# Two hypergraph convolutions with layer norms and a doubled residual

A Trainium2 kernel in raw Bass, and a series of changes to it. Each change is traced through the code, then its result is given.

The kernel processes N graphs as a software pipeline: `run` calls `slot(m, j)` for graph 2m + j on every engine, and each slot also prepares the next two graphs and finishes earlier ones. SyncE loads and stores, TensorE does the transposes and matmuls in PSUM, ScalarE takes most high F32R parts and the activations, VectorE takes most low parts, the statistics and the scalings, and GpSimd builds further products in SBUF. Per-graph inputs and outputs use two buffers chosen by `j % 2`, while PSUM is cut into fixed banks (`zr`, `ys`, `aps`, `qs`, `ts`) most of which several stages share. One-time setup splits W1, folds gamma, centring and beta into W2, and takes edge weights from row 0 of `adj`. Order across engines, and between most dependent instructions of one engine, comes from counting semaphores, with thresholds `ones_`, `tiles` and `loads` in the slots and constants in the setup.

## The inputs

The reference program's inputs, by name, type and shape:

~~~text
x: float32 [32, 256, 256]
adj: float32 [32, 256, 256]
L0_gnn_W1: float32 [512, 256]
L0_gnn_b1: float32 [512]
L0_gnn_gamma: float32 [512]
L0_gnn_beta: float32 [512]
L0_gnn_W2: float32 [256, 512]
L0_gnn_b2: float32 [256]
~~~

## The kernel

This version passes the check below.

~~~python
from contextlib import ExitStack
import concourse.bass as bass
from concourse import mybir
ALU = mybir.AluOpType
ACT = mybir.ActivationFunctionType
F32 = mybir.dt.float32
F32R = mybir.dt.float32r
BF16 = mybir.dt.bfloat16
AX_X = mybir.AxisListType.X
P = 128
EPS = 1e-5
SUMS = 32
TINY = 1.1754944e-38
def hypergraph_resnorm_kernel(nc, x, adj, W1, b1, gamma, beta, W2, b2, out):
    N, C, DI = x.shape
    DH = W1.shape[0]
    DO = W2.shape[0]
    CT, ET, DT, HT_, OT = C // P, C // P, DI // P, DH // P, DO // P
    assert C == 2 * P and DI == DO == 2 * P and DH == 4 * P and N % 2 == 0 and N >= 12
    x_rows = x.rearrange("n (p t) d -> n p t d", t=CT)
    adj_rows = adj.rearrange("n (p t) e -> n p t e", t=CT)
    out_rows = out.rearrange("n (p t) d -> n p t d", t=CT)
    with ExitStack() as ctx:
        def sb(name, shape, dt=F32):
            return ctx.enter_context(nc.sbuf_tensor(name, shape, dt))
        def bank(name, shape):
            return ctx.enter_context(nc.psum_tensor(name, shape, F32))
        def sem(name):
            return ctx.enter_context(nc.semaphore(name))
        ident = sb("ident", [P, P])
        ident_b = sb("ident_b", [P, P], BF16)
        ones = sb("ones", [P, P])
        eps = sb("eps", [P, 1])
        w1_in = sb("w1_in", [P, HT_, DI])
        w2_in = sb("w2_in", [P, OT, DH])
        gamma_all = sb("gamma_all", [P, DH])
        beta_all = sb("beta_all", [P, DH])
        wrow_in = sb("wrow_in", [N, C])
        b1_all = sb("b1_all", [P, DH])
        b2_all = sb("b2_all", [P, DO])
        edge_w = sb("edge_w", [P, ET, N, 2], F32R)
        w1_hi = sb("w1_hi", [P, DT, DH], F32R)
        w1_lo = sb("w1_lo", [P, DT, DH], F32R)
        w2_g = sb("w2_g", [P, OT, DH])
        w2_part = sb("w2_part", [P, OT, DH // SUMS])
        w2_sum = sb("w2_sum", [P, OT])
        w2_shift = sb("w2_shift", [P, OT])
        w2_c = sb("w2_c", [P, OT, DH])
        w2_b = sb("w2_b", [P, OT, DH])
        beta_col = sb("beta_col", [P, OT])
        beta_rep = sb("beta_rep", [P, OT, P])
        w2_hi = sb("w2_hi", [P, HT_, DO], F32R)
        w2_lo = sb("w2_lo", [P, HT_, DO], F32R)
        beta_w2 = sb("beta_w2", [P, DO])
        x_in = [sb(f"x_in{j}", [P, CT, DI]) for j in range(2)]
        adj_in = [sb(f"adj_in{j}", [P, CT, C]) for j in range(2)]
        res = [sb(f"res{j}", [P, CT, DO]) for j in range(2)]
        t_sb = [sb(f"t_sb{j}", [P, CT, DO]) for j in range(2)]
        out_sb = [sb(f"out_sb{j}", [P, CT, DO]) for j in range(2)]
        a_hi = [sb(f"a_hi{j}", [P, CT, C], F32R) for j in range(2)]
        a_lo = [sb(f"a_lo{j}", [P, CT, C], F32R) for j in range(2)]
        node_inv = [sb(f"node_inv{j}", [P, CT]) for j in range(2)]
        h = sb("h", [P, CT, C], BF16)
        ht = sb("ht", [P, ET, C], F32R)
        edge_n = sb("edge_n", [P, ET])
        edge_n1 = sb("edge_n1", [P, ET])
        edge_inv = sb("edge_inv", [P, ET])
        edge_inv_hi = sb("edge_inv_hi", [P, ET], F32R)
        edge_inv_lo = sb("edge_inv_lo", [P, ET])
        hb_hi = sb("hb_hi", [P, ET, C + 2], F32R)
        hb_lo = sb("hb_lo", [P, ET, C], F32R)
        node_w = sb("node_w", [P, CT])
        node_w1 = sb("node_w1", [P, CT])
        node_r = sb("node_r", [P, CT])
        x_hi = sb("x_hi", [P, CT, DI], F32R)
        x_lo = sb("x_lo", [P, CT, DI], F32R)
        x2 = sb("x2", [P, CT, DO])
        p_hi = sb("p_hi", [P, DT, C], F32R)
        p_lo = sb("p_lo", [P, DT, C], F32R)
        v = sb("v", [P, CT, DH])
        r = sb("r", [P, CT, DH])
        st = sb("st", [P, 2 * CT, 6])
        mv = sb("mv", [P, 2 * CT, 2])
        sd = sb("sd", [P, 2 * CT])
        sd_inv = sb("sd_inv", [P, 2 * CT])
        newton_a = sb("newton_a", [P, 2 * CT])
        newton_b = sb("newton_b", [P, 2 * CT])
        rstd = sb("rstd", [P, 2 * CT])
        shift = sb("shift", [P, CT])
        spare = sb("spare", [P, 3])
        r_hi = sb("r_hi", [P, HT_, C], F32R)
        r_lo = sb("r_lo", [P, HT_, C], F32R)
        y = sb("y", [P, CT, DO])
        y_hi = sb("y_hi", [P, CT, DO], F32R)
        y_lo = sb("y_lo", [P, CT, DO], F32R)
        zr = [bank(f"zr{k}", [P, 512]) for k in range(2)]
        ys = [bank(f"ys{t}", [P, 512]) for t in range(2)]
        aps = bank("aps", [P, CT, 512])
        qs = bank("qs", [P, 512])
        ts = ctx.enter_context(nc.psum_tensor("ts", [P, 1024], BF16))
        z_ps = zr
        r_ps = [b[:, :].rearrange("p (k c) -> p k c", k=2) for b in zr]
        y_ps = [b[:, 0:DO] for b in ys]
        a_ps = aps[:, :, 0:C]
        d_ps = aps[:, :, C:C + 2]
        p_ps = aps[:, 0, :].rearrange("p (k c) -> p k c", k=DT)
        q_ps = qs[:, :].rearrange("p (t o) -> p t o", t=CT)
        t_ps = ts[:, 0:ET * C].rearrange("p (k c) -> p k c", k=ET)
        w1_ps = zr
        w2_ps = [b[:, :].rearrange("p (k o) -> p k o", k=2) for b in ys]
        wcol_ps = qs[:, DO:DO + ET * N].rearrange("p (k n) -> p k n", k=ET)
        beta_ps = qs[:, 0:DO]
        s_wrow = sem("s_edge_weights_loaded")
        s_w1 = sem("s_w1_loaded")
        s_w2 = sem("s_w2_loaded")
        s_gamma = sem("s_gamma_loaded")
        s_beta = sem("s_beta_loaded")
        s_b1 = sem("s_b1_loaded")
        s_b2 = sem("s_b2_loaded")
        s_zeroed = sem("s_zeroed")
        s_ones = sem("s_ones_made")
        s_const = sem("s_const_made")
        s_root = sem("s_root_taken")
        s_ewT = sem("s_edge_w_transposed")
        s_ewh = sem("s_edge_w_hi")
        s_ewl = sem("s_edge_w_lo")
        s_w1T = sem("s_w1_transposed")
        s_w1h = sem("s_w1_hi")
        s_w1l = sem("s_w1_lo")
        s_w2g = sem("s_w2_gamma")
        s_w2s = sem("s_w2_sums")
        s_w2m = sem("s_w2_means")
        s_w2c = sem("s_w2_centred")
        s_w2T = sem("s_w2_transposed")
        s_w2h = sem("s_w2_hi")
        s_w2l = sem("s_w2_lo")
        s_w2b = sem("s_w2_beta")
        s_bsum = sem("s_beta_sums")
        s_brep = sem("s_beta_rep")
        s_bT = sem("s_beta_w2_spread")
        s_bw2 = sem("s_beta_w2")
        x_loaded = [sem(f"x_loaded{j}") for j in range(2)]
        adj_loaded = [sem(f"adj_loaded{j}") for j in range(2)]
        out_stored = [sem(f"out_stored{j}") for j in range(2)]
        h_done = sem("h_done")
        edge_w_done = sem("edge_w_done")
        T_done = sem("T_done")
        A_tile = sem("A_tile")
        P_done = sem("P_done")
        Z_tile = sem("Z_tile")
        R_half = sem("R_half")
        Y_tile = sem("Y_tile")
        Q_done = sem("Q_done")
        ht_tile = sem("ht_tile")
        edge_n1_done = sem("edge_n1_done")
        edge_inv_done = sem("edge_inv_done")
        edge_hi_done = sem("edge_hi_done")
        edge_lo_done = sem("edge_lo_done")
        hb_hi_done = sem("hb_hi_done")
        hb_lo_done = sem("hb_lo_done")
        a_hi_tile = sem("a_hi_tile")
        a_lo_tile = sem("a_lo_tile")
        node_w_tile = sem("node_w_tile")
        node_w1_done = sem("node_w1_done")
        node_r_done = sem("node_r_done")
        node_inv_done = sem("node_inv_done")
        x_hi_done = sem("x_hi_done")
        x_lo_done = sem("x_lo_done")
        x2_done = sem("x2_done")
        res_done = sem("res_done")
        p_hi_done = sem("p_hi_done")
        p_lo_done = sem("p_lo_done")
        v_tile = sem("v_tile")
        r_tile = sem("r_tile")
        st1_tile = sem("st1_tile")
        r_hi_tile = sem("r_hi_tile")
        r_lo_tile = sem("r_lo_tile")
        y_tile = sem("y_tile")
        y_hi_tile = sem("y_hi_tile")
        y_lo_tile = sem("y_lo_tile")
        t_tile = sem("t_tile")
        st2_tile = sem("st2_tile")
        mv_done = sem("mv_done")
        sd_done = sem("sd_done")
        sd_inv_done = sem("sd_inv_done")
        newton_a_done = sem("newton_a_done")
        newton_b_done = sem("newton_b_done")
        rstd_done = sem("rstd_done")
        shift_done = sem("shift_done")
        out_tile = sem("out_tile")
        def known(m, j):
            return not isinstance(m, int) or 0 <= 2 * m + j < N
        def ones_(m, j):
            return 2 * m + (j + 1)
        def tiles(m, j, t):
            return 4 * m + (2 * j + t + 1)
        def loads(m, j):
            return 16 * m + 16 * (j // 2 + 1)
        def wait(eng, s, value):
            if not isinstance(value, int) or value > 0:
                eng.wait_ge(s, value)
        def run(eng, slot, setup=None, ahead=2):
            slot(-1, 0)
            if setup:
                setup()
            slot(-1, 1)
            for m in range(2):
                slot(m, 0)
                slot(m, 1)
            whole = (N - ahead) // 2
            with eng.Fori(2, whole) as m:
                slot(m, 0)
                slot(m, 1)
            for m in range(whole, N // 2):
                slot(m, 0)
                slot(m, 1)
            slot(N // 2, 0)
            slot(N // 2, 1)
        block = ctx.enter_context(nc.Block())
        @block.sync
        def _(sp):
            def load_x(m, j):
                if known(m, j):
                    sp.dma_start(x_in[j % 2][:, :, :], x_rows[2 * m + j]).then_inc(x_loaded[j % 2], 16)
            def load_adj(m, j):
                if known(m, j):
                    sp.dma_start(adj_in[j % 2][:, :, :], adj_rows[2 * m + j]).then_inc(adj_loaded[j % 2], 16)
            def rows(a):
                return a.rearrange("(a d) -> a d", a=1).broadcast_to([P, a.shape[0]])
            load_adj(0, 0)
            sp.dma_start(wrow_in[:, :], adj[:, 0, :]).then_inc(s_wrow, 16)
            load_x(0, 0)
            sp.dma_start(w1_in[:, :, :], W1.rearrange("(k p) d -> p k d", p=P)).then_inc(s_w1, 16)
            sp.dma_start(w2_in[:, :, :], W2.rearrange("(k p) h -> p k h", p=P)).then_inc(s_w2, 16)
            sp.dma_start(gamma_all[:, :], rows(gamma)).then_inc(s_gamma, 16)
            load_adj(0, 1)
            sp.dma_start(b2_all[:, :], rows(b2)).then_inc(s_b2, 16)
            sp.dma_start(b1_all[:, :], rows(b1)).then_inc(s_b1, 16)
            sp.dma_start(beta_all[:, :], rows(beta)).then_inc(s_beta, 16)
            load_x(0, 1)
            def slot(m, j):
                if known(m, j + 4) and known(m, j + 2):
                    wait(sp, h_done, ones_(m, j + 2))
                    load_adj(m, j + 4)
                if known(m, j + 3) and known(m, j + 1):
                    wait(sp, x_hi_done, ones_(m, j + 1))
                    wait(sp, x_lo_done, ones_(m, j + 1))
                    wait(sp, x2_done, ones_(m, j + 1))
                    load_x(m, j + 3)
                if known(m, j - 2):
                    wait(sp, out_tile, tiles(m, j - 2, 1))
                    sp.dma_start(out_rows[2 * m + (j - 2)], out_sb[j % 2][:, :, :]) \
                      .then_inc(out_stored[j % 2], 16)
            run(sp, slot, ahead=4)
            sp.wait_ge(out_stored[0], 16 * (N // 2))
            sp.wait_ge(out_stored[1], 16 * (N // 2))
        @block.tensor
        def _(pe):
            def transpose_h(m, j):
                wait(pe, h_done, ones_(m, j))
                wait(pe, ht_tile, tiles(m, j - 1, 1))
                for t in range(CT):
                    for k in range(ET):
                        ins = pe.transpose(t_ps[:, k, t * P:(t + 1) * P], h[:, t, k * P:(k + 1) * P],
                                           ident_b[:, :])
                ins.then_inc(T_done, 1)
            def build_a(m, j):
                wait(pe, hb_hi_done, ones_(m, j))
                wait(pe, hb_lo_done, ones_(m, j))
                wait(pe, edge_w_done, ones_(m, j))
                wait(pe, p_lo_done, ones_(m, j - 1))
                wait(pe, node_w_tile, tiles(m, j - 1, 1))
                for t in range(CT):
                    at = slice(t * P, (t + 1) * P)
                    for k in range(ET):
                        pe.matmul(aps[:, t, 0:C + 2], ht[:, k, at], hb_hi[:, k, :], start=(k == 0),
                                  stop=False)
                        ins = pe.matmul(a_ps[:, t, :], ht[:, k, at], hb_lo[:, k, :], start=False,
                                        stop=(k == ET - 1))
                    ins.then_inc(A_tile, 1)
            def aggregate_x(m, j):
                wait(pe, x_hi_done, ones_(m, j))
                wait(pe, x_lo_done, ones_(m, j))
                wait(pe, a_hi_tile, tiles(m, j, 1))
                wait(pe, a_lo_tile, tiles(m, j, 0))
                wait(pe, node_w_tile, tiles(m, j, 0))
                n = j % 2
                for k in range(DT):
                    at = slice(k * P, (k + 1) * P)
                    for t in range(CT):
                        for xx in (x_hi, x_lo):
                            pe.matmul(p_ps[:, k, :], xx[:, t, at], a_hi[n][:, t, :],
                                      start=(t == 0 and xx is x_hi), stop=False)
                    for t in range(CT):
                        if k == 0 and t == 1:
                            wait(pe, a_lo_tile, tiles(m, j, 1))
                        ins = pe.matmul(p_ps[:, k, :], x_hi[:, t, at], a_lo[n][:, t, :], start=False,
                                        stop=(t == CT - 1))
                ins.then_inc(P_done, 1)
            def hidden(m, j):
                wait(pe, p_hi_done, ones_(m, j))
                wait(pe, r_lo_tile, tiles(m, j - 1, 1))
                for t in range(CT):
                    at = slice(t * P, (t + 1) * P)
                    for k in range(DT):
                        for w in (w1_hi, w1_lo):
                            pe.matmul(z_ps[t][:, :], p_hi[:, k, at], w[:, k, :],
                                      start=(k == 0 and w is w1_hi), stop=False)
                    if t == 0:
                        wait(pe, p_lo_done, ones_(m, j))
                    for k in range(DT):
                        ins = pe.matmul(z_ps[t][:, :], p_lo[:, k, at], w1_hi[:, k, :], start=False,
                                        stop=(k == DT - 1))
                    ins.then_inc(Z_tile, 1)
            def transpose_r(m, j):
                wait(pe, v_tile, tiles(m, j, 1))
                for t in range(CT):
                    wait(pe, r_tile, tiles(m, j, t))
                    for k in range(HT_):
                        ins = pe.transpose(r_ps[k // 2][:, k % 2, t * P:(t + 1) * P],
                                           r[:, t, k * P:(k + 1) * P], ident[:, :])
                        if t == CT - 1 and k % 2:
                            ins.then_inc(R_half, 1)
            def project(m, j, t):
                wait(pe, y_tile, tiles(m, j - 1, t))
                at = slice(t * P, (t + 1) * P)
                for k in range(HT_):
                    if t == 0 and k % 2 == 0:
                        wait(pe, r_hi_tile, tiles(m, j, k // 2))
                    for w in (w2_hi, w2_lo):
                        pe.matmul(y_ps[t], r_hi[:, k, at], w[:, k, :],
                                  start=(k == 0 and w is w2_hi), stop=False)
                for k in range(HT_):
                    if t == 0 and k % 2 == 0:
                        wait(pe, r_lo_tile, tiles(m, j, k // 2))
                    ins = pe.matmul(y_ps[t], r_lo[:, k, at], w2_hi[:, k, :], start=False,
                                    stop=(k == HT_ - 1))
                ins.then_inc(Y_tile, 1)
            def aggregate_y(m, j):
                wait(pe, t_tile, tiles(m, j - 1, 1))
                wait(pe, y_hi_tile, tiles(m, j, 1))
                n = j % 2
                for t in range(CT):
                    at = slice(t * P, (t + 1) * P)
                    for k in range(CT):
                        for a in (a_hi, a_lo):
                            pe.matmul(q_ps[:, t, :], a[n][:, k, at], y_hi[:, k, :],
                                      start=(k == 0 and a is a_hi), stop=False)
                    if t == 0:
                        wait(pe, y_lo_tile, tiles(m, j, 1))
                    for k in range(CT):
                        ins = pe.matmul(q_ps[:, t, :], a_hi[n][:, k, at], y_lo[:, k, :], start=False,
                                        stop=(k == CT - 1))
                ins.then_inc(Q_done, 1)
            def warm_up(times):
                for _ in range(times):
                    pe.transpose(y_ps[0][:, 0:P], ident[:, :], ident[:, :])
            def setup():
                pe.wait_ge(s_wrow, 16)
                for k in range(ET):
                    ins = pe.transpose(wcol_ps[:, k, :], wrow_in[:, k * P:(k + 1) * P], ident[0:N, 0:N])
                ins.then_inc(s_ewT, 1)
                warm_up(4)
                pe.wait_ge(s_w1, 16)
                for d in range(DT):
                    for k in range(HT_):
                        ins = pe.transpose(w1_ps[d][:, k * P:(k + 1) * P], w1_in[:, k, d * P:(d + 1) * P],
                                           ident[:, :])
                    ins.then_inc(s_w1T, 1)
                pe.wait_ge(s_ewl, 1)
            def setup_w2():
                pe.wait_ge(s_w2c, OT)
                for k in range(HT_):
                    for o in range(OT):
                        ins = pe.transpose(w2_ps[k // 2][:, k % 2, o * P:(o + 1) * P],
                                           w2_c[:, o, k * P:(k + 1) * P], ident[:, :])
                    if k % 2:
                        ins.then_inc(s_w2T, 1)
            def setup_beta():
                pe.wait_ge(s_brep, OT)
                for o in range(OT):
                    ins = pe.transpose(beta_ps[:, o * P:(o + 1) * P], beta_rep[:, o, :], ident[:, :])
                ins.then_inc(s_bT, 1)
            def slot(m, j):
                if known(m, j):
                    if isinstance(m, int) and 2 * m + j == 0:
                        pe.wait_ge(s_w1h, DT)
                        pe.wait_ge(s_w1l, DT)
                    hidden(m, j)
                if isinstance(m, int) and 2 * m + j == 0:
                    setup_w2()
                if known(m, j - 1):
                    if isinstance(m, int) and 2 * m + j == 1:
                        pe.wait_ge(s_bw2, 1)
                    aggregate_y(m, j - 1)
                if known(m, j + 1):
                    build_a(m, j + 1)
                if known(m, j):
                    transpose_r(m, j)
                if known(m, j + 2):
                    transpose_h(m, j + 2)
                if known(m, j + 1):
                    aggregate_x(m, j + 1)
                if isinstance(m, int) and 2 * m + j == 0:
                    setup_beta()
                if isinstance(m, int) and 2 * m + j == 0:
                    pe.wait_ge(s_w2h, 2)
                    pe.wait_ge(s_w2l, 2)
                if known(m, j):
                    project(m, j, 0)
                if known(m, j):
                    project(m, j, 1)
            pe.wait_ge(s_const, 3)
            warm_up(9)
            run(pe, slot, setup)
        @block.vector
        def _(dve):
            def setup():
                dve.wait_ge(s_ewT, 1)
                dve.tensor_copy(edge_w[:, :, :, 0], wcol_ps).then_inc(s_ewh, 1)
                dve.wait_ge(s_ewh, 1)
                dve.tensor_tensor(edge_w[:, :, :, 1], wcol_ps, edge_w[:, :, :, 0].bitcast(F32),
                                  ALU.subtract).then_inc(s_ewl, 1)
                edge_weight(0, 0)
                for d in range(DT):
                    dve.wait_ge(s_w1h, d + 1)
                    dve.tensor_tensor(w1_lo[:, d, :], w1_ps[d][:, :], w1_hi[:, d, :].bitcast(F32),
                                      ALU.subtract).then_inc(s_w1l, 1)
            def setup_w2_sums():
                dve.wait_ge(s_w2g, OT)
                dve.tensor_reduce(w2_part[:, :, :], w2_g[:, :, :].rearrange("p o (a b) -> p o a b", b=SUMS),
                                  AX_X, ALU.add).then_inc(s_w2s, 1)
            def setup_w2_centre():
                dve.wait_ge(s_w2s, 1)
                dve.tensor_reduce(w2_sum[:, :], w2_part[:, :, :], AX_X, ALU.add).then_inc(s_w2s, 1)
                dve.wait_ge(s_w2s, 2)
                dve.tensor_scalar(w2_shift[:, :], w2_sum[:, :], -1.0 / DH, None, ALU.mult).then_inc(s_w2m, 1)
                dve.wait_ge(s_w2m, 1)
                for o in range(OT):
                    dve.tensor_scalar(w2_c[:, o, :], w2_g[:, o, :], w2_shift[:, o:o + 1], None,
                                      ALU.add).then_inc(s_w2c, 1)
            def setup_w2():
                for k in range(2):
                    dve.wait_ge(s_w2h, k + 1)
                    dve.tensor_tensor(w2_lo[:, 2 * k:2 * k + 2, :], w2_ps[k],
                                      w2_hi[:, 2 * k:2 * k + 2, :].bitcast(F32),
                                      ALU.subtract).then_inc(s_w2l, 1)
            def setup_beta_row():
                dve.wait_ge(s_bT, 1)
                dve.tensor_copy(beta_w2[:, :], beta_ps).then_inc(s_bw2, 1)
            def conv1_out(m, j, t):
                if t == 0:
                    wait(dve, node_inv_done, ones_(m, j))
                    wait(dve, R_half, tiles(m, j - 1, 1))
                    if isinstance(m, int) and 2 * m + j == 0:
                        dve.wait_ge(s_b1, 16)
                wait(dve, r_tile, tiles(m, j - 1, t))
                wait(dve, Z_tile, tiles(m, j, t))
                dve.scalar_tensor_tensor(v[:, t, :], z_ps[t][:, :], node_inv[j % 2][:, t:t + 1],
                                         b1_all[:, :], ALU.mult, ALU.add).then_inc(v_tile, 1)
            def stats1(m, j, t):
                wait(dve, r_tile, tiles(m, j, t))
                wait(dve, mv_done, ones_(m, j - 1))
                dve.bn_stats(st[:, t, :], r[:, t, :]).then_inc(st1_tile, 1)
            def stats2(m, j, t):
                wait(dve, t_tile, tiles(m, j, t))
                wait(dve, mv_done, ones_(m, j + 1))
                dve.bn_stats(st[:, CT + t, :], t_sb[j % 2][:, t, :]).then_inc(st2_tile, 1)
            def columns(m, j):
                return (0 if known(m, j) else CT), (2 * CT if known(m, j - 2) else CT)
            def before_means(m, j):
                if known(m, j):
                    wait(dve, st1_tile, tiles(m, j, 1))
                if known(m, j - 2):
                    wait(dve, st2_tile, tiles(m, j - 2, 1))
                wait(dve, sd_done, ones_(m, j - 1))
                wait(dve, newton_a_done, ones_(m, j - 1))
                wait(dve, shift_done, ones_(m, j - 3))
            def means(m, j):
                a, b = columns(m, j)
                for c in range(a, b):
                    ins = dve.bn_aggr(mv[:, c, :], st[:, c, :])
                ins.then_inc(mv_done, 1)
            def invert(m, j):
                a, b = columns(m, j)
                wait(dve, sd_done, ones_(m, j))
                wait(dve, rstd_done, ones_(m, j - 1))
                dve.reciprocal(sd_inv[:, a:b], sd[:, a:b]).then_inc(sd_inv_done, 1)
            def newton1(m, j):
                a, b = columns(m, j)
                wait(dve, sd_inv_done, ones_(m, j))
                wait(dve, newton_b_done, ones_(m, j - 1))
                dve.scalar_tensor_tensor(newton_a[:, a:b], mv[:, a:b, 1], EPS, sd_inv[:, a:b],
                                         ALU.add, ALU.mult).then_inc(newton_a_done, 1)
            def newton2(m, j):
                a, b = columns(m, j)
                wait(dve, newton_a_done, ones_(m, j))
                wait(dve, rstd_done, ones_(m, j - 1))
                dve.scalar_tensor_tensor(newton_b[:, a:b], newton_a[:, a:b], -0.5, sd_inv[:, a:b],
                                         ALU.mult, ALU.mult).then_inc(newton_b_done, 1)
            def newton3(m, j):
                a, b = columns(m, j)
                wait(dve, newton_b_done, ones_(m, j))
                if known(m, j - 1):
                    wait(dve, y_tile, tiles(m, j - 1, 1))
                wait(dve, out_tile, tiles(m, j - 3, 1))
                dve.scalar_tensor_tensor(rstd[:, a:b], newton_b[:, a:b], 1.5, sd_inv[:, a:b],
                                         ALU.add, ALU.mult).then_inc(rstd_done, 1)
            def shifts(m, j):
                wait(dve, rstd_done, ones_(m, j))
                wait(dve, out_tile, tiles(m, j - 3, 1))
                dve.scalar_tensor_tensor(shift[:, :], mv[:, CT:, 0], -1.0, rstd[:, CT:],
                                         ALU.mult, ALU.mult).then_inc(shift_done, 1)
            def conv2_out(m, j, t):
                if t == 0:
                    wait(dve, Q_done, ones_(m, j))
                    wait(dve, res_done, ones_(m, j))
                wait(dve, out_tile, tiles(m, j - 2, t))
                dve.scalar_tensor_tensor(t_sb[j % 2][:, t, :], q_ps[:, t, :], node_inv[j % 2][:, t:t + 1],
                                         res[j % 2][:, t, :], ALU.mult, ALU.add).then_inc(t_tile, 1)
            def split_r(m, j, k):
                wait(dve, r_hi_tile, tiles(m, j, k))
                wait(dve, Y_tile, tiles(m, j - 1, 1))
                dve.tensor_tensor(r_lo[:, 2 * k:2 * k + 2, :], r_ps[k],
                                  r_hi[:, 2 * k:2 * k + 2, :].bitcast(F32), ALU.subtract).then_inc(r_lo_tile, 1)
            def split_a(m, j, t):
                wait(dve, a_hi_tile, tiles(m, j, t))
                if t == 0:
                    wait(dve, Q_done, ones_(m, j - 2))
                dve.tensor_tensor(a_lo[j % 2][:, t, :], a_ps[:, t, :], a_hi[j % 2][:, t, :].bitcast(F32),
                                  ALU.subtract).then_inc(a_lo_tile, 1)
            def project_out(m, j, t):
                if t == 0:
                    wait(dve, rstd_done, ones_(m, j))
                if isinstance(m, int) and 2 * m + j == 0:
                    dve.wait_ge(s_bw2, 1)
                wait(dve, Y_tile, tiles(m, j, t))
                wait(dve, y_lo_tile, tiles(m, j - 1, t))
                wait(dve, y_hi_tile, tiles(m, j - 1, t))
                dve.scalar_tensor_tensor(y[:, t, :], y_ps[t], rstd[:, t:t + 1], beta_w2[:, :],
                                         ALU.mult, ALU.add).then_inc(y_tile, 1)
            def node_weight(m, j, t):
                wait(dve, a_hi_tile, tiles(m, j, t))
                wait(dve, node_inv_done, ones_(m, j - 1))
                dve.tensor_reduce(node_w[:, t:t + 1], d_ps[:, t, :], AX_X, ALU.add).then_inc(node_w_tile, 1)
            def node_guard(m, j):
                wait(dve, node_w_tile, tiles(m, j, 1))
                dve.tensor_scalar(node_w1[:, :], node_w[:, :], TINY, None, ALU.max).then_inc(node_w1_done, 1)
            def node_recip(m, j):
                wait(dve, node_w1_done, ones_(m, j))
                dve.reciprocal(node_r[:, :], node_w1[:, :]).then_inc(node_r_done, 1)
            def node_inverse(m, j):
                wait(dve, node_r_done, ones_(m, j))
                wait(dve, t_tile, tiles(m, j - 2, 1))
                dve.scalar_tensor_tensor(node_inv[j % 2][:, :], node_w[:, :], 0.0, node_r[:, :],
                                         ALU.is_gt, ALU.mult).then_inc(node_inv_done, 1)
            def incidence(m, j):
                wait(dve, adj_loaded[j % 2], loads(m, j))
                wait(dve, T_done, ones_(m, j - 1))
                dve.tensor_scalar(h[:, :, :], adj_in[j % 2][:, :, :], 0.0, None,
                                  ALU.not_equal).then_inc(h_done, 1)
            def edge_weight(m, j):
                if isinstance(m, int) and 2 * m + j == 0:
                    dve.wait_ge(s_ewl, 1)
                wait(dve, A_tile, tiles(m, j - 1, 1))
                if isinstance(m, int):
                    w = edge_w[:, :, 2 * m + j, :]
                else:
                    w = edge_w[:, :, bass.ds(2 * m + j, 1), :].rearrange("p k n h -> p k (n h)")
                dve.tensor_scalar(hb_hi[:, :, C:C + 2], w.bitcast(F32), 1.0, None, ALU.mult) \
                   .then_inc(edge_w_done, 1)
            def edge_guard(m, j):
                wait(dve, ht_tile, tiles(m, j, 1))
                dve.tensor_scalar(edge_n1[:, :], edge_n[:, :], 1.0, None, ALU.max).then_inc(edge_n1_done, 1)
            def edge_recip(m, j):
                wait(dve, edge_n1_done, ones_(m, j))
                dve.reciprocal(edge_inv[:, :], edge_n1[:, :]).then_inc(edge_inv_done, 1)
            def edge_split(m, j):
                wait(dve, edge_inv_done, ones_(m, j))
                dve.tensor_tensor(edge_inv_hi[:, :], edge_inv[:, :], ones[:, 0:ET],
                                   ALU.mult).then_inc(edge_hi_done, 1)
                wait(dve, edge_hi_done, ones_(m, j))
                dve.tensor_tensor(edge_inv_lo[:, :], edge_inv[:, :], edge_inv_hi[:, :].bitcast(F32),
                                   ALU.subtract).then_inc(edge_lo_done, 1)
            def hb_low(m, j):
                wait(dve, edge_lo_done, ones_(m, j))
                wait(dve, A_tile, tiles(m, j - 1, 1))
                dve.tensor_tensor(hb_lo[:, :, :], ht[:, :, :].bitcast(F32),
                                   edge_inv_lo[:, :].unsqueeze(2).broadcast_to([P, ET, C]),
                                   ALU.mult).then_inc(hb_lo_done, 1)
            def split_p(m, j):
                wait(dve, p_hi_done, ones_(m, j))
                wait(dve, Z_tile, tiles(m, j - 1, 1))
                dve.tensor_tensor(p_lo[:, :, :], p_ps, p_hi[:, :, :].bitcast(F32),
                                  ALU.subtract).then_inc(p_lo_done, 1)
            def slot(m, j):
                i = 2 * m + j if isinstance(m, int) else None
                rows = known(m, j) or known(m, j - 2)
                k = 2 * m + j - N + 1 if i else 0
                if known(m, j + 1) and i != -1:
                    edge_weight(m, j + 1)
                if known(m, j + 2):
                    incidence(m, j + 2)
                if known(m, j):
                    conv1_out(m, j, 0)
                    conv1_out(m, j, 1)
                if known(m, j):
                    stats1(m, j, 0)
                    if i != 0:
                        stats1(m, j, 1)
                if known(m, j + 1):
                    split_a(m, j + 1, 0)
                    node_weight(m, j + 1, 0)
                    split_a(m, j + 1, 1)
                    node_weight(m, j + 1, 1)
                if i == 0:
                    setup_w2()
                    stats1(m, j, 1)
                if rows:
                    before_means(m, j)
                last = known(m, j - 1) and not known(m, j)
                if known(m, j - 1) and not last:
                    conv2_out(m, j - 1, 0)
                elif rows:
                    dve.memset(spare[:, k:k + 1], 0.0)
                if rows:
                    means(m, j)
                if known(m, j):
                    split_r(m, j, 0)
                if rows:
                    invert(m, j)
                if known(m, j):
                    split_r(m, j, 1)
                if i == 0:
                    setup_beta_row()
                if rows:
                    newton1(m, j)
                if known(m, j - 1) and not last:
                    conv2_out(m, j - 1, 1)
                if rows:
                    newton2(m, j)
                if known(m, j + 2):
                    edge_guard(m, j + 2)
                if known(m, j + 1):
                    node_guard(m, j + 1)
                if rows:
                    newton3(m, j)
                if known(m, j + 2):
                    edge_recip(m, j + 2)
                if i == -2:
                    edge_split(m, j + 2)
                    hb_low(m, j + 2)
                if known(m, j + 1):
                    node_recip(m, j + 1)
                if i == -1:
                    setup_w2_sums()
                if known(m, j):
                    project_out(m, j, 0)
                if known(m, j + 1):
                    split_p(m, j + 1)
                if i == -1:
                    setup_w2_centre()
                if known(m, j):
                    project_out(m, j, 1)
                if known(m, j - 2):
                    shifts(m, j)
                if known(m, j + 1):
                    node_inverse(m, j + 1)
                if last:
                    conv2_out(m, j - 1, 0)
                    conv2_out(m, j - 1, 1)
                if known(m, j - 1):
                    stats2(m, j - 1, 0)
                    stats2(m, j - 1, 1)
            run(dve, slot, setup)
        @block.scalar
        def _(act):
            def setup():
                for d in range(DT):
                    act.wait_ge(s_w1T, d + 1)
                    act.copy(w1_hi[:, d, :], w1_ps[d][:, :]).then_inc(s_w1h, 1)
            def setup_w2():
                for k in range(2):
                    act.wait_ge(s_w2T, k + 1)
                    act.copy(w2_hi[:, 2 * k:2 * k + 2, :], w2_ps[k]).then_inc(s_w2h, 1)
            def setup_beta():
                act.wait_ge(s_w2b, OT)
                for o in range(OT):
                    act.activation(w2_b[:, o, :], w2_b[:, o, :], ACT.Copy,
                                   accum_out=beta_col[:, o:o + 1]).then_inc(s_bsum, 1)
            def incidence(m, j, k):
                if k == 0:
                    wait(act, T_done, ones_(m, j))
                    wait(act, A_tile, tiles(m, j - 1, 1))
                    wait(act, hb_lo_done, ones_(m, j - 1))
                    wait(act, hb_hi_done, ones_(m, j - 1))
                    wait(act, edge_n1_done, ones_(m, j - 1))
                act.activation(ht[:, k, :], t_ps[:, k, :], ACT.Copy,
                               accum_out=edge_n[:, k:k + 1]).then_inc(ht_tile, 1)
            def y_high(m, j, t):
                wait(act, y_tile, tiles(m, j, t))
                wait(act, Q_done, ones_(m, j - 1))
                act.copy(y_hi[:, t, :], y[:, t, :]).then_inc(y_hi_tile, 1)
            def relu(m, j, t):
                wait(act, v_tile, tiles(m, j, t))
                wait(act, R_half, tiles(m, j - 1, 1))
                wait(act, st1_tile, tiles(m, j - 1, t))
                act.activation(r[:, t, :], v[:, t, :], ACT.Relu).then_inc(r_tile, 1)
            def r_high(m, j, k):
                wait(act, R_half, tiles(m, j, k))
                wait(act, Y_tile, tiles(m, j - 1, 1))
                act.copy(r_hi[:, 2 * k:2 * k + 2, :], r_ps[k]).then_inc(r_hi_tile, 1)
            def deviations(m, j):
                a, b = (0 if known(m, j) else CT), (2 * CT if known(m, j - 2) else CT)
                wait(act, mv_done, ones_(m, j))
                wait(act, sd_inv_done, ones_(m, j - 1))
                act.activation(sd[:, a:b], mv[:, a:b, 1], ACT.Sqrt, bias=eps[:, 0:1]).then_inc(sd_done, 1)
            def a_high(m, j, t):
                wait(act, A_tile, tiles(m, j, t))
                if t == 0:
                    wait(act, Q_done, ones_(m, j - 2))
                act.copy(a_hi[j % 2][:, t, :], a_ps[:, t, :]).then_inc(a_hi_tile, 1)
            def p_high(m, j):
                wait(act, P_done, ones_(m, j))
                wait(act, Z_tile, tiles(m, j - 1, 1))
                act.copy(p_hi[:, :, :], p_ps).then_inc(p_hi_done, 1)
            def normalise(m, j, t):
                if t == 0:
                    wait(act, shift_done, ones_(m, j))
                    wait(act, out_stored[j % 2], loads(m, j - 2))
                act.activation(out_sb[j % 2][:, t, :], t_sb[j % 2][:, t, :], ACT.Identity,
                               bias=shift[:, t:t + 1], scale=rstd[:, CT + t:CT + t + 1]).then_inc(out_tile, 1)
            def x_high(m, j):
                wait(act, x_loaded[j % 2], loads(m, j))
                wait(act, P_done, ones_(m, j - 1))
                act.copy(x_hi[:, :, :], x_in[j % 2][:, :, :]).then_inc(x_hi_done, 1)
            def double(m, j):
                wait(act, x_loaded[j % 2], loads(m, j))
                wait(act, res_done, ones_(m, j - 1))
                act.activation(x2[:, :, :], x_in[j % 2][:, :, :], ACT.Copy, scale=2.0).then_inc(x2_done, 1)
            def slot(m, j):
                if known(m, j):
                    relu(m, j, 0)
                i = 2 * m + j if isinstance(m, int) else None
                if known(m, j + 1) and i != -1:
                    x_high(m, j + 1)
                if known(m, j):
                    relu(m, j, 1)
                if known(m, j + 1):
                    a_high(m, j + 1, 0)
                    a_high(m, j + 1, 1)
                if i == 0:
                    setup_w2()
                if known(m, j):
                    r_high(m, j, 0)
                    r_high(m, j, 1)
                if known(m, j) or known(m, j - 2):
                    deviations(m, j)
                if known(m, j + 2):
                    incidence(m, j + 2, 0)
                    incidence(m, j + 2, 1)
                if known(m, j + 1):
                    p_high(m, j + 1)
                if i == -2:
                    x_high(m, j + 2)
                if i == -1:
                    setup_beta()
                if known(m, j + 1):
                    double(m, j + 1)
                if known(m, j):
                    y_high(m, j, 0)
                    y_high(m, j, 1)
                if known(m, j - 2):
                    normalise(m, j - 2, 0)
                    normalise(m, j - 2, 1)
            act.wait_ge(s_const, 3)
            act.activation(sd[:, :], ones[:, 0:2 * CT], ACT.Sqrt, bias=eps[:, 0:1]).then_inc(s_root, 1)
            act.wait_ge(s_root, 1)
            run(act, slot, setup)
        @block.gpsimd
        def _(pool):
            def setup_w2():
                pool.wait_ge(s_w2, 16)
                pool.wait_ge(s_gamma, 16)
                for o in range(OT):
                    pool.tensor_tensor(w2_g[:, o, :], w2_in[:, o, :], gamma_all[:, :],
                                       ALU.mult).then_inc(s_w2g, 1)
            def setup_beta():
                pool.wait_ge(s_beta, 16)
                for o in range(OT):
                    pool.tensor_tensor(w2_b[:, o, :], w2_in[:, o, :], beta_all[:, :],
                                       ALU.mult).then_inc(s_w2b, 1)
            def setup_beta_rep():
                pool.wait_ge(s_bsum, 2)
                for o in range(OT):
                    pool.tensor_scalar(beta_rep[:, o, :], ones[:, :], beta_col[:, o:o + 1], 1.0,
                                       ALU.mult, ALU.mult).then_inc(s_brep, 1)
            def y_low(m, j, t):
                wait(pool, y_hi_tile, tiles(m, j, t))
                wait(pool, y_tile, tiles(m, j, t))
                wait(pool, Q_done, ones_(m, j - 1))
                pool.tensor_tensor(y_lo[:, t, :], y[:, t, :], y_hi[:, t, :].bitcast(F32),
                                   ALU.subtract).then_inc(y_lo_tile, 1)
            def hb_high(m, j):
                wait(pool, edge_inv_done, ones_(m, j))
                wait(pool, ht_tile, tiles(m, j, 1))
                wait(pool, A_tile, tiles(m, j - 1, 1))
                pool.tensor_tensor(hb_hi[:, :, 0:C], ht[:, :, :].bitcast(F32),
                                   edge_inv[:, :].unsqueeze(2).broadcast_to([P, ET, C]),
                                   ALU.mult).then_inc(hb_hi_done, 1)
            def edge_split(m, j):
                wait(pool, edge_inv_done, ones_(m, j))
                pool.tensor_tensor(edge_inv_hi[:, :], edge_inv[:, :], ones[:, 0:ET],
                                   ALU.mult).then_inc(edge_hi_done, 1)
                wait(pool, edge_hi_done, ones_(m, j))
                pool.tensor_tensor(edge_inv_lo[:, :], edge_inv[:, :], edge_inv_hi[:, :].bitcast(F32),
                                   ALU.subtract).then_inc(edge_lo_done, 1)
            def hb_low(m, j):
                wait(pool, edge_lo_done, ones_(m, j))
                wait(pool, A_tile, tiles(m, j - 1, 1))
                pool.tensor_tensor(hb_lo[:, :, :], ht[:, :, :].bitcast(F32),
                                   edge_inv_lo[:, :].unsqueeze(2).broadcast_to([P, ET, C]),
                                   ALU.mult).then_inc(hb_lo_done, 1)
            def x_low(m, j):
                wait(pool, x_hi_done, ones_(m, j))
                wait(pool, x_loaded[j % 2], loads(m, j))
                wait(pool, P_done, ones_(m, j - 1))
                pool.tensor_tensor(x_lo[:, :, :], x_in[j % 2][:, :, :], x_hi[:, :, :].bitcast(F32),
                                   ALU.subtract).then_inc(x_lo_done, 1)
            def residual(m, j):
                if isinstance(m, int) and 2 * m + j == 0:
                    pool.wait_ge(s_b2, 16)
                wait(pool, x2_done, ones_(m, j))
                wait(pool, t_tile, tiles(m, j - 2, 1))
                pool.tensor_tensor(res[j % 2][:, :, :], x2[:, :, :],
                                   b2_all[:, :].unsqueeze(1).broadcast_to([P, CT, DO]),
                                   ALU.add).then_inc(res_done, 1)
            def slot(m, j):
                i = 2 * m + j if isinstance(m, int) else None
                if known(m, j + 1) and i != -1:
                    hb_low(m, j + 1)
                    x_low(m, j + 1)
                if i == -1:
                    setup_w2()
                    setup_beta()
                if i == 0:
                    setup_beta_rep()
                if known(m, j):
                    residual(m, j)
                if known(m, j + 2):
                    hb_high(m, j + 2)
                if i == -2:
                    x_low(m, j + 2)
                elif known(m, j + 2):
                    edge_split(m, j + 2)
                if known(m, j):
                    y_low(m, j, 0)
                    y_low(m, j, 1)
            pool.memset(ident[:, :], 0.0).then_inc(s_zeroed, 1)
            pool.memset(ones[:, :], 1.0).then_inc(s_ones, 1)
            pool.wait_ge(s_zeroed, 1)
            pool.affine_select(out=ident[:, :], in_=ident[:, :], compare_op=ALU.not_equal, fill=1.0,
                               base=0, pattern=[[-1, P]], channel_multiplier=1).then_inc(s_const, 1)
            pool.memset(eps[:, :], EPS).then_inc(s_const, 1)
            pool.wait_ge(s_const, 2)
            pool.wait_ge(s_ones, 1)
            pool.tensor_copy(ident_b[:, :], ident[:, :]).then_inc(s_const, 1)
            run(pool, slot)
_INS = ["x", "adj", "L0_gnn_W1", "L0_gnn_b1", "L0_gnn_gamma", "L0_gnn_beta", "L0_gnn_W2", "L0_gnn_b2"]
def kernel(**inputs):
    import numpy as _np
    import concourse.bacc as _bacc
    from concourse import mybir as _mybir
    from concourse.bass_utils import run_bass_kernel_spmd as _run
    nc = _bacc.Bacc("TRN2", target_bir_lowering=False, num_devices=1)
    arrays, args = {}, []
    for name in _INS:
        a = _np.ascontiguousarray(inputs[name])
        arrays[f"in_{name}_dram"] = a
        args.append(nc.dram_tensor(f"in_{name}_dram", a.shape, _mybir.dt.from_np(a.dtype),
                                   kind="ExternalInput").ap())
    shape = arrays["in_x_dram"].shape
    args.append(nc.dram_tensor("out_0_dram", shape, _mybir.dt.from_np(_np.dtype("float32")),
                               kind="ExternalOutput").ap())
    hypergraph_resnorm_kernel(nc, *args)
    r = _run(nc, [arrays], core_ids=[0])
    return r.results[0]["out_0_dram"]
~~~

## The check

Each version is built for the chip and then run in the instruction-level simulator with its race detector on. The run must end, and the outputs must be finite and agree with the reference within bounds. A version can fail by a data race (a PSUM bank conflict among them), a semaphore race, a deadlock, NaN or inf, wrong values, a read of memory that it has not written, or a refusal by the build. The simulator fills memory that was never written with NaN and refuses most reads of bytes that still belong to an earlier tile.

## Change 1, to the kernel above

~~~diff
--- before.py
+++ after.py
@@ -9,7 +9,6 @@
 AX_X = mybir.AxisListType.X
 P = 128
 EPS = 1e-5
-SUMS = 32
 TINY = 1.1754944e-38
 def hypergraph_resnorm_kernel(nc, x, adj, W1, b1, gamma, beta, W2, b2, out):
     N, C, DI = x.shape
@@ -42,8 +41,8 @@
         w1_hi = sb("w1_hi", [P, DT, DH], F32R)
         w1_lo = sb("w1_lo", [P, DT, DH], F32R)
         w2_g = sb("w2_g", [P, OT, DH])
-        w2_part = sb("w2_part", [P, OT, DH // SUMS])
         w2_sum = sb("w2_sum", [P, OT])
+        w2_spare = sb("w2_spare", [P, DH])
         w2_shift = sb("w2_shift", [P, OT])
         w2_c = sb("w2_c", [P, OT, DH])
         w2_b = sb("w2_b", [P, OT, DH])
@@ -352,15 +351,11 @@
                         ins = pe.matmul(q_ps[:, t, :], a_hi[n][:, k, at], y_lo[:, k, :], start=False,
                                         stop=(k == CT - 1))
                 ins.then_inc(Q_done, 1)
-            def warm_up(times):
-                for _ in range(times):
-                    pe.transpose(y_ps[0][:, 0:P], ident[:, :], ident[:, :])
             def setup():
                 pe.wait_ge(s_wrow, 16)
                 for k in range(ET):
                     ins = pe.transpose(wcol_ps[:, k, :], wrow_in[:, k * P:(k + 1) * P], ident[0:N, 0:N])
                 ins.then_inc(s_ewT, 1)
-                warm_up(4)
                 pe.wait_ge(s_w1, 16)
                 for d in range(DT):
                     for k in range(HT_):
@@ -387,8 +382,6 @@
                         pe.wait_ge(s_w1h, DT)
                         pe.wait_ge(s_w1l, DT)
                     hidden(m, j)
-                if isinstance(m, int) and 2 * m + j == 0:
-                    setup_w2()
                 if known(m, j - 1):
                     if isinstance(m, int) and 2 * m + j == 1:
                         pe.wait_ge(s_bw2, 1)
@@ -401,17 +394,18 @@
                     transpose_h(m, j + 2)
                 if known(m, j + 1):
                     aggregate_x(m, j + 1)
-                if isinstance(m, int) and 2 * m + j == 0:
-                    setup_beta()
+                if isinstance(m, int) and 2 * m + j == -1:
+                    setup_w2()
                 if isinstance(m, int) and 2 * m + j == 0:
                     pe.wait_ge(s_w2h, 2)
                     pe.wait_ge(s_w2l, 2)
                 if known(m, j):
                     project(m, j, 0)
+                if isinstance(m, int) and 2 * m + j == 0:
+                    setup_beta()
                 if known(m, j):
                     project(m, j, 1)
             pe.wait_ge(s_const, 3)
-            warm_up(9)
             run(pe, slot, setup)
         @block.vector
         def _(dve):
@@ -426,14 +420,8 @@
                     dve.wait_ge(s_w1h, d + 1)
                     dve.tensor_tensor(w1_lo[:, d, :], w1_ps[d][:, :], w1_hi[:, d, :].bitcast(F32),
                                       ALU.subtract).then_inc(s_w1l, 1)
-            def setup_w2_sums():
-                dve.wait_ge(s_w2g, OT)
-                dve.tensor_reduce(w2_part[:, :, :], w2_g[:, :, :].rearrange("p o (a b) -> p o a b", b=SUMS),
-                                  AX_X, ALU.add).then_inc(s_w2s, 1)
             def setup_w2_centre():
-                dve.wait_ge(s_w2s, 1)
-                dve.tensor_reduce(w2_sum[:, :], w2_part[:, :, :], AX_X, ALU.add).then_inc(s_w2s, 1)
-                dve.wait_ge(s_w2s, 2)
+                dve.wait_ge(s_w2s, OT)
                 dve.tensor_scalar(w2_shift[:, :], w2_sum[:, :], -1.0 / DH, None, ALU.mult).then_inc(s_w2m, 1)
                 dve.wait_ge(s_w2m, 1)
                 for o in range(OT):
@@ -604,18 +592,16 @@
                 if known(m, j):
                     conv1_out(m, j, 0)
                     conv1_out(m, j, 1)
+                if i == 0:
+                    setup_w2()
                 if known(m, j):
                     stats1(m, j, 0)
-                    if i != 0:
-                        stats1(m, j, 1)
+                    stats1(m, j, 1)
                 if known(m, j + 1):
                     split_a(m, j + 1, 0)
                     node_weight(m, j + 1, 0)
                     split_a(m, j + 1, 1)
                     node_weight(m, j + 1, 1)
-                if i == 0:
-                    setup_w2()
-                    stats1(m, j, 1)
                 if rows:
                     before_means(m, j)
                 last = known(m, j - 1) and not known(m, j)
@@ -631,8 +617,6 @@
                     invert(m, j)
                 if known(m, j):
                     split_r(m, j, 1)
-                if i == 0:
-                    setup_beta_row()
                 if rows:
                     newton1(m, j)
                 if known(m, j - 1) and not last:
@@ -653,13 +637,13 @@
                 if known(m, j + 1):
                     node_recip(m, j + 1)
                 if i == -1:
-                    setup_w2_sums()
+                    setup_w2_centre()
+                if i == 0:
+                    setup_beta_row()
                 if known(m, j):
                     project_out(m, j, 0)
                 if known(m, j + 1):
                     split_p(m, j + 1)
-                if i == -1:
-                    setup_w2_centre()
                 if known(m, j):
                     project_out(m, j, 1)
                 if known(m, j - 2):
@@ -679,6 +663,12 @@
                 for d in range(DT):
                     act.wait_ge(s_w1T, d + 1)
                     act.copy(w1_hi[:, d, :], w1_ps[d][:, :]).then_inc(s_w1h, 1)
+            def setup_w2_rows():
+                act.wait_ge(s_w2g, OT)
+                for o in range(OT):
+                    act.activation(w2_spare[:, :], w2_g[:, o, :], ACT.Copy,
+                                   accum_out=w2_sum[:, o:o + 1]).then_inc(s_w2s, 1)
+                    act.wait_ge(s_w2s, o + 1)
             def setup_w2():
                 for k in range(2):
                     act.wait_ge(s_w2T, k + 1)
@@ -759,6 +749,8 @@
                 if known(m, j + 2):
                     incidence(m, j + 2, 0)
                     incidence(m, j + 2, 1)
+                if i == -1:
+                    setup_w2_rows()
                 if known(m, j + 1):
                     p_high(m, j + 1)
                 if i == -2:
~~~

The change moves the row sums of `w2_g` from VectorE to ScalarE, drops the warm-up transposes and re-places the W2 and beta setup steps in the slots. Two things are to be checked: whether the waits linking `setup_beta`, `s_bT`, `setup_beta_row` and `project_out` can all be met in each engine's program order, and whether `w2_sum` is complete under `s_w2s` before `setup_w2_centre` reads it.

For graph 0 TensorE runs `project` for t = 0, `setup_beta()`, then `project` for t = 1. Neither `project` waits on `y_tile`, since `tiles(m, j - 1, t)` is -1 and 0, and the `s_w2l` and `r_lo_tile` counts come from `setup_w2` and `split_r`, both above `setup_beta_row()` on VectorE. `setup_beta` needs `s_brep` at 2 from GpSimd, fed by `s_bsum` from ScalarE's previous slot. So `s_bT` becomes 1, and `project_out` meets `Y_tile` 1 and 2. VectorE's `s_w2h` waits are met too: ScalarE reaches `setup_w2` after `relu` and `a_high`, which need `conv1_out` and `edge_weight`, already issued.

ScalarE's `setup_w2_rows` issues two activations, one per column of `w2_sum`, each with `.then_inc(s_w2s, 1)`; `act.wait_ge(s_w2s, o + 1)` separates their writes of `w2_spare`. VectorE's `dve.wait_ge(s_w2s, OT)` asks for 2, every increment there is, so both columns are complete. TensorE waits for `s_w2c` only after `aggregate_x`, whose `a_lo_tile` counts VectorE raises before `setup_w2_centre`.

Verdict: it passes the check.

Result: the version passed the check.

## Change 2, on top of change 1

~~~diff
--- before.py
+++ after.py
@@ -10,6 +10,7 @@
 P = 128
 EPS = 1e-5
 TINY = 1.1754944e-38
+SUMS = 32
 def hypergraph_resnorm_kernel(nc, x, adj, W1, b1, gamma, beta, W2, b2, out):
     N, C, DI = x.shape
     DH = W1.shape[0]
@@ -41,8 +42,8 @@
         w1_hi = sb("w1_hi", [P, DT, DH], F32R)
         w1_lo = sb("w1_lo", [P, DT, DH], F32R)
         w2_g = sb("w2_g", [P, OT, DH])
-        w2_sum = sb("w2_sum", [P, OT])
-        w2_spare = sb("w2_spare", [P, DH])
+        w2_part = sb("w2_part", [P, OT, DH // SUMS])
+        w2_mean = sb("w2_mean", [P, OT])
         w2_shift = sb("w2_shift", [P, OT])
         w2_c = sb("w2_c", [P, OT, DH])
         w2_b = sb("w2_b", [P, OT, DH])
@@ -415,15 +416,25 @@
                 dve.wait_ge(s_ewh, 1)
                 dve.tensor_tensor(edge_w[:, :, :, 1], wcol_ps, edge_w[:, :, :, 0].bitcast(F32),
                                   ALU.subtract).then_inc(s_ewl, 1)
-                edge_weight(0, 0)
                 for d in range(DT):
                     dve.wait_ge(s_w1h, d + 1)
                     dve.tensor_tensor(w1_lo[:, d, :], w1_ps[d][:, :], w1_hi[:, d, :].bitcast(F32),
                                       ALU.subtract).then_inc(s_w1l, 1)
+            def setup_w2_rows():
+                dve.wait_ge(s_w2, 16)
+                dve.wait_ge(s_gamma, 16)
+                for o in range(OT):
+                    dve.tensor_tensor(w2_g[:, o, :], w2_in[:, o, :], gamma_all[:, :],
+                                      ALU.mult).then_inc(s_w2g, 1)
             def setup_w2_centre():
-                dve.wait_ge(s_w2s, OT)
-                dve.tensor_scalar(w2_shift[:, :], w2_sum[:, :], -1.0 / DH, None, ALU.mult).then_inc(s_w2m, 1)
-                dve.wait_ge(s_w2m, 1)
+                dve.wait_ge(s_w2g, OT)
+                dve.tensor_reduce(w2_part[:, :, :], w2_g[:, :, :].rearrange("p o (a b) -> p o a b", b=SUMS),
+                                  AX_X, ALU.add).then_inc(s_w2s, 1)
+                dve.wait_ge(s_w2s, 1)
+                dve.tensor_reduce(w2_mean[:, :], w2_part[:, :, :], AX_X, ALU.add).then_inc(s_w2s, 1)
+                dve.wait_ge(s_w2s, 2)
+                dve.tensor_scalar(w2_shift[:, :], w2_mean[:, :], -1.0 / DH, None, ALU.mult).then_inc(s_w2s, 1)
+                dve.wait_ge(s_w2s, 3)
                 for o in range(OT):
                     dve.tensor_scalar(w2_c[:, o, :], w2_g[:, o, :], w2_shift[:, o:o + 1], None,
                                       ALU.add).then_inc(s_w2c, 1)
@@ -585,16 +596,15 @@
                 i = 2 * m + j if isinstance(m, int) else None
                 rows = known(m, j) or known(m, j - 2)
                 k = 2 * m + j - N + 1 if i else 0
-                if known(m, j + 1) and i != -1:
+                if known(m, j + 1):
                     edge_weight(m, j + 1)
                 if known(m, j + 2):
                     incidence(m, j + 2)
+                if i == -1:
+                    setup_w2_rows()
                 if known(m, j):
                     conv1_out(m, j, 0)
                     conv1_out(m, j, 1)
-                if i == 0:
-                    setup_w2()
-                if known(m, j):
                     stats1(m, j, 0)
                     stats1(m, j, 1)
                 if known(m, j + 1):
@@ -602,6 +612,8 @@
                     node_weight(m, j + 1, 0)
                     split_a(m, j + 1, 1)
                     node_weight(m, j + 1, 1)
+                if i == -1:
+                    setup_w2_centre()
                 if rows:
                     before_means(m, j)
                 last = known(m, j - 1) and not known(m, j)
@@ -636,8 +648,6 @@
                     hb_low(m, j + 2)
                 if known(m, j + 1):
                     node_recip(m, j + 1)
-                if i == -1:
-                    setup_w2_centre()
                 if i == 0:
                     setup_beta_row()
                 if known(m, j):
@@ -650,6 +660,8 @@
                     shifts(m, j)
                 if known(m, j + 1):
                     node_inverse(m, j + 1)
+                if i == -1:
+                    setup_w2()
                 if last:
                     conv2_out(m, j - 1, 0)
                     conv2_out(m, j - 1, 1)
@@ -663,12 +675,6 @@
                 for d in range(DT):
                     act.wait_ge(s_w1T, d + 1)
                     act.copy(w1_hi[:, d, :], w1_ps[d][:, :]).then_inc(s_w1h, 1)
-            def setup_w2_rows():
-                act.wait_ge(s_w2g, OT)
-                for o in range(OT):
-                    act.activation(w2_spare[:, :], w2_g[:, o, :], ACT.Copy,
-                                   accum_out=w2_sum[:, o:o + 1]).then_inc(s_w2s, 1)
-                    act.wait_ge(s_w2s, o + 1)
             def setup_w2():
                 for k in range(2):
                     act.wait_ge(s_w2T, k + 1)
@@ -739,8 +745,6 @@
                 if known(m, j + 1):
                     a_high(m, j + 1, 0)
                     a_high(m, j + 1, 1)
-                if i == 0:
-                    setup_w2()
                 if known(m, j):
                     r_high(m, j, 0)
                     r_high(m, j, 1)
@@ -749,13 +753,12 @@
                 if known(m, j + 2):
                     incidence(m, j + 2, 0)
                     incidence(m, j + 2, 1)
-                if i == -1:
-                    setup_w2_rows()
                 if known(m, j + 1):
                     p_high(m, j + 1)
                 if i == -2:
                     x_high(m, j + 2)
                 if i == -1:
+                    setup_w2()
                     setup_beta()
                 if known(m, j + 1):
                     double(m, j + 1)
@@ -771,13 +774,8 @@
             run(act, slot, setup)
         @block.gpsimd
         def _(pool):
-            def setup_w2():
+            def setup_beta():
                 pool.wait_ge(s_w2, 16)
-                pool.wait_ge(s_gamma, 16)
-                for o in range(OT):
-                    pool.tensor_tensor(w2_g[:, o, :], w2_in[:, o, :], gamma_all[:, :],
-                                       ALU.mult).then_inc(s_w2g, 1)
-            def setup_beta():
                 pool.wait_ge(s_beta, 16)
                 for o in range(OT):
                     pool.tensor_tensor(w2_b[:, o, :], w2_in[:, o, :], beta_all[:, :],
@@ -833,7 +831,6 @@
                     hb_low(m, j + 1)
                     x_low(m, j + 1)
                 if i == -1:
-                    setup_w2()
                     setup_beta()
                 if i == 0:
                     setup_beta_rep()
~~~

The change moves the `w2_g` product and its row sums to VectorE, and shifts the first `edge_weight` and the `w2_hi`/`w2_lo` split into the slot before graph 0. Two things are to be checked: whether `edge_w_done` for graph 0 still follows `s_ewl` and precedes `build_a`, and whether the `s_w2c`, `s_w2T`, `s_w2h` waits in that slot form no cycle with `p_high` and `split_p`.

In the slot with `i == -1`, m is -1 and j is 1, so the call is `edge_weight(-1, 2)`. There `2 * m + j` is 0, which keeps `dve.wait_ge(s_ewl, 1)`; VectorE's `setup`, run before this slot, raises `s_ewl`. The `A_tile` threshold `tiles(-1, 1, 1)` is 0 and is skipped. The instruction fills columns C and C + 1 of `hb_hi`, apart from GpSimd's columns 0 to C - 1, and raises `edge_w_done` to 1. TensorE's `build_a(-1, 2)` waits for `ones_(-1, 2)`, also 1, so both orders hold.

In that slot VectorE runs `split_a`, `setup_w2_centre`, `split_p`, `setup_w2`. TensorE runs `aggregate_x`, then its `setup_w2`; ScalarE runs `p_high`, then its `setup_w2`. VectorE raises `s_w2c` to 2 ahead of `split_p`, `P_done` needs from VectorE only work issued ahead of `setup_w2_centre`, `split_a` and `node_weight` last, and `s_w2T` and `s_w2h` follow in that direction, so no cycle exists. Inside `setup_w2_centre`, `s_w2g` at 2 covers both rows of `w2_g`, and `s_w2s` at 1, 2 and 3 orders `w2_part`, `w2_mean` and `w2_shift`.

Verdict: it passes the check.

Result: the version passed the check.

## Change 3, to the kernel above

~~~diff
--- before.py
+++ after.py
@@ -354,13 +354,13 @@
                 ins.then_inc(Q_done, 1)
             def warm_up(times):
                 for _ in range(times):
-                    pe.transpose(y_ps[0][:, 0:P], ident[:, :], ident[:, :])
+                    pe.transpose(beta_ps[:, 0:P], ident[:, :], ident[:, :])
             def setup():
                 pe.wait_ge(s_wrow, 16)
                 for k in range(ET):
                     ins = pe.transpose(wcol_ps[:, k, :], wrow_in[:, k * P:(k + 1) * P], ident[0:N, 0:N])
                 ins.then_inc(s_ewT, 1)
-                warm_up(4)
+                warm_up(9)
                 pe.wait_ge(s_w1, 16)
                 for d in range(DT):
                     for k in range(HT_):
@@ -411,7 +411,7 @@
                 if known(m, j):
                     project(m, j, 1)
             pe.wait_ge(s_const, 3)
-            warm_up(9)
+            warm_up(10)
             run(pe, slot, setup)
         @block.vector
         def _(dve):
~~~

The change points the warm-up transposes at `beta_ps` instead of `y_ps[0]` and raises their counts to ten before the setup and nine after the `wcol_ps` transposes. Two things are to be checked: whether TensorE stays out of the `qs` bank while VectorE reads `wcol_ps` after `s_ewT`, and whether `setup_beta` overwrites all of `beta_ps` before `setup_beta_row` reads it.

`qs` is [P, 512] in fp32, 2048 bytes per partition, so it fills one PSUM bank. `beta_ps` is its columns 0 to 255, and `wcol_ps` begins at column 256. TensorE's `setup` writes `wcol_ps` with two transposes, the second raising `s_ewT`, and then issues nine warm-ups into `beta_ps[:, 0:P]` with no wait between. In its `setup` VectorE needs only `s_ewT` at 1 to run `dve.tensor_copy(edge_w[:, :, :, 0], wcol_ps)`. That count says nothing about the nine later writes, and `pe.wait_ge(s_ewl, 1)` stands behind them all.

So VectorE's read and TensorE's writes meet unordered in one bank on all 128 partitions. The Trainium skill's page "PSUM — Partial Sum Buffer" states that such a pair collides even on disjoint columns, and that the read can return wrong data: a chip is harmed as well.

`setup_beta` is in order: its two transposes cover 2 × 128 = 256 columns, later in TensorE's program than every warm-up, and `s_bT` guards the copy. The race on `qs` decides.

Verdict: it fails with a data race.

Result: the version failed with a data race.

~~~text
PsumBankConflict: PSUM bank conflict (core 0): DVE READ(qs) and the earlier PE WRITE(qs) both use PSUM bank 6, partitions 0-31, and nothing orders them: the earlier instruction is PE instruction #25 and engine DVE is only synchronized with PE instructions through #16. Two engines may not access one 2048-byte PSUM bank within the same 32-partition quadrant at the same time, reads included and whether or not their bytes overlap (here partitions 0-127 on PE and 0-127 on DVE): the bank is one single-ported RAM per partition and the hardware does not arbitrate. On trn2 the NEFF runs to completion and NRT reports TRAINIUM_NC_ERROR_TYPE_PSUM_COLLISION (NRT_EXEC_COMPLETED_WITH_ERR, code 1004), a colliding read can return corrupted data and a colliding Activation or DVE write is mostly dropped; measured for every pairing of a PE write, an Activation read or write and a DVE read or write in one block, clean across quadrants and across banks. Order the two with a semaphore wait, or put them on different banks. (neuron-cc's scheduler fences such pairs, in a pass concourse does not run; Tile serializes the accesses to each PSUM bank.)
[cut]
~~~

## Change 4, on top of change 2

~~~diff
--- before.py
+++ after.py
@@ -129,7 +129,6 @@
         s_w1l = sem("s_w1_lo")
         s_w2g = sem("s_w2_gamma")
         s_w2s = sem("s_w2_sums")
-        s_w2m = sem("s_w2_means")
         s_w2c = sem("s_w2_centred")
         s_w2T = sem("s_w2_transposed")
         s_w2h = sem("s_w2_hi")
@@ -228,9 +227,9 @@
             def rows(a):
                 return a.rearrange("(a d) -> a d", a=1).broadcast_to([P, a.shape[0]])
             load_adj(0, 0)
-            sp.dma_start(wrow_in[:, :], adj[:, 0, :]).then_inc(s_wrow, 16)
             load_x(0, 0)
             sp.dma_start(w1_in[:, :, :], W1.rearrange("(k p) d -> p k d", p=P)).then_inc(s_w1, 16)
+            sp.dma_start(wrow_in[:, :], adj[:, 0, :]).then_inc(s_wrow, 16)
             sp.dma_start(w2_in[:, :, :], W2.rearrange("(k p) h -> p k h", p=P)).then_inc(s_w2, 16)
             sp.dma_start(gamma_all[:, :], rows(gamma)).then_inc(s_gamma, 16)
             load_adj(0, 1)
@@ -758,7 +757,6 @@
                 if i == -2:
                     x_high(m, j + 2)
                 if i == -1:
-                    setup_w2()
                     setup_beta()
                 if known(m, j + 1):
                     double(m, j + 1)
@@ -774,8 +772,13 @@
             run(act, slot, setup)
         @block.gpsimd
         def _(pool):
+            def setup_w2():
+                pool.wait_ge(s_w2, 16)
+                pool.wait_ge(s_gamma, 16)
+                for o in range(OT):
+                    pool.tensor_tensor(w2_g[:, o, :], w2_in[:, o, :], gamma_all[:, :],
+                                       ALU.mult).then_inc(s_w2g, 1)
             def setup_beta():
-                pool.wait_ge(s_w2, 16)
                 pool.wait_ge(s_beta, 16)
                 for o in range(OT):
                     pool.tensor_tensor(w2_b[:, o, :], w2_in[:, o, :], beta_all[:, :],
@@ -831,6 +834,7 @@
                     hb_low(m, j + 1)
                     x_low(m, j + 1)
                 if i == -1:
+                    setup_w2()
                     setup_beta()
                 if i == 0:
                     setup_beta_rep()
~~~

The change adds a `setup_w2` on GpSimd that forms `w2_g`, removes the ScalarE call of `setup_w2`, deletes `s_w2m` and issues the `wrow_in` load later. Two things are to be checked: whether `s_w2h` still reaches the counts that TensorE and VectorE wait for, and whether all writes of `w2_g` are ordered before `setup_w2_centre` reads it under `s_w2g`.

The only line that raises `s_w2h` is `act.copy(w2_hi[:, 2 * k:2 * k + 2, :], w2_ps[k]).then_inc(s_w2h, 1)` in ScalarE's `setup_w2`, and the diff removes that function's one call. The count stays 0, while VectorE's `setup_w2` waits for 1 and TensorE waits for 2 before `project`. Those waits can never be met. Deleting `s_w2m` is harmless, since the version it starts from no longer uses it.

`w2_g` now has two writers in the slot with `i == -1`: GpSimd's new `setup_w2` and VectorE's `setup_w2_rows`, which the diff keeps. Both wait for `s_w2` and `s_gamma` at 16 and then write the same two rows; neither waits for the other. `s_w2g` receives four increments, yet `dve.wait_ge(s_w2g, OT)` asks for 2, which two products of row o = 0 can supply before row 1 is written.

VectorE issues `setup_w2_rows` well before its `s_w2h` wait, and a deadlock shows only once all engines stand still. The unordered writes of `w2_g` are therefore met first.

Verdict: it fails with a data race.

Result: the version failed with a data race.

~~~text
RaceCondition: Single-core race (core 0)
WRITE(w2_g) without proper synchronization with prior op WRITE(w2_g) which is Pool instruction #13, but this WRITE is only synchronized with Pool instructions through #10.
Prior Instruction I-2415 :  PL TensorTensor wait:S[s_gamma_loaded]>=16 out=[dt.float32@w2_g_set:[[1024, 128], [1, 512]]] in=[dt.float32@w2_in_set:[[1024, 128], [1, 512]], dt.float32@gamma_all_set:[[512, 128], [1, 512]]] op=AluOpType.mult  update:S[s_w2_gamma]++1
Current Instruction I-1132 : DVE TensorTensor wait:S[s_gamma_loaded]>=16 out=[dt.float32@w2_g_set:[[1024, 128], [1, 512]]] in=[dt.float32@w2_in_set:[[1024, 128], [1, 512]], dt.float32@gamma_all_set:[[512, 128], [1, 512]]] op=AluOpType.mult  update:S[s_w2_gamma]++1
~~~

## Change 5, to the kernel above

This one passes the check and is taken as given; later changes start from it.

~~~diff
--- before.py
+++ after.py
@@ -360,7 +360,6 @@
                 for k in range(ET):
                     ins = pe.transpose(wcol_ps[:, k, :], wrow_in[:, k * P:(k + 1) * P], ident[0:N, 0:N])
                 ins.then_inc(s_ewT, 1)
-                warm_up(4)
                 pe.wait_ge(s_w1, 16)
                 for d in range(DT):
                     for k in range(HT_):
~~~

## Change 6, on top of change 5

~~~diff
--- before.py
+++ after.py
@@ -354,12 +354,13 @@
                 ins.then_inc(Q_done, 1)
             def warm_up(times):
                 for _ in range(times):
-                    pe.transpose(y_ps[0][:, 0:P], ident[:, :], ident[:, :])
+                    pe.transpose(beta_ps[:, 0:P], ident[:, :], ident[:, :])
             def setup():
                 pe.wait_ge(s_wrow, 16)
                 for k in range(ET):
                     ins = pe.transpose(wcol_ps[:, k, :], wrow_in[:, k * P:(k + 1) * P], ident[0:N, 0:N])
                 ins.then_inc(s_ewT, 1)
+                warm_up(8)
                 pe.wait_ge(s_w1, 16)
                 for d in range(DT):
                     for k in range(HT_):
@@ -410,7 +411,7 @@
                 if known(m, j):
                     project(m, j, 1)
             pe.wait_ge(s_const, 3)
-            warm_up(9)
+            warm_up(12)
             run(pe, slot, setup)
         @block.vector
         def _(dve):
~~~

The change redirects the warm-up transposes from `y_ps[0]` to `beta_ps`, runs twelve at the start, and puts eight between the `wcol_ps` transposes and the wait on `s_w1`. Two things are to be checked: whether `beta_ps` holds only the results of `setup_beta` when `setup_beta_row` copies it, and whether VectorE's reads of `wcol_ps` are kept apart from TensorE's writes to the same `qs` bank.

`setup_beta` runs in graph 0's slot, after all twenty warm-ups in TensorE's program. Its two transposes write `beta_ps[:, o * P:(o + 1) * P]` for o = 0 and 1, all 256 columns, and the second raises `s_bT`. `setup_beta_row` waits for `s_bT` at 1, and TensorE's `aggregate_y` writes `qs` again only after `s_bw2`. So the copy takes only what `setup_beta` wrote.

`wcol_ps` is `qs[:, DO:DO + ET * N]`, and `beta_ps` is `qs[:, 0:DO]`; `qs` itself is 512 fp32 values per partition, exactly one 2 KiB bank. The second `wcol_ps` transpose raises `s_ewT`, and eight warm-ups into the same bank follow at once. VectorE, released by `dve.wait_ge(s_ewT, 1)`, reads `wcol_ps` into `edge_w` meanwhile. TensorE's first wait on VectorE's reads, `pe.wait_ge(s_ewl, 1)`, ends `setup`, behind the eight.

No semaphore orders those writes and that read. The Trainium skill's page "PSUM — Partial Sum Buffer" counts collisions by bank and quadrant, so separate columns give no protection, and a chip can return wrong edge weights.

Verdict: it fails with a data race.

Result: the version failed with a data race.

~~~text
PsumBankConflict: PSUM bank conflict (core 0): DVE READ(qs) and the earlier PE WRITE(qs) both use PSUM bank 6, partitions 0-31, and nothing orders them: the earlier instruction is PE instruction #26 and engine DVE is only synchronized with PE instructions through #18. Two engines may not access one 2048-byte PSUM bank within the same 32-partition quadrant at the same time, reads included and whether or not their bytes overlap (here partitions 0-127 on PE and 0-127 on DVE): the bank is one single-ported RAM per partition and the hardware does not arbitrate. On trn2 the NEFF runs to completion and NRT reports TRAINIUM_NC_ERROR_TYPE_PSUM_COLLISION (NRT_EXEC_COMPLETED_WITH_ERR, code 1004), a colliding read can return corrupted data and a colliding Activation or DVE write is mostly dropped; measured for every pairing of a PE write, an Activation read or write and a DVE read or write in one block, clean across quadrants and across banks. Order the two with a semaphore wait, or put them on different banks. (neuron-cc's scheduler fences such pairs, in a pass concourse does not run; Tile serializes the accesses to each PSUM bank.)
[cut]
~~~
